# A change to a kernel

A Trainium2 kernel in raw Bass. Each change is traced through the code before it is run; then its result is given, and at the end why.

## The inputs

From the reference program:

~~~python
kernel_name = 'mk_gnn_resnorm_d4_gnn_r64_f66bf6'
~~~

The reference program's inputs, by name, type and shape:

~~~text
x: float32 [100000, 64]
src: int32 [25000]
dst: int32 [25000]
edge_attr_3: float32 [25000, 3]
L0_gnn_Wd1: float32 [3, 64]
L0_gnn_bd1: float32 [64]
L0_gnn_g1: float32 [64]
L0_gnn_b1: float32 [64]
L0_gnn_Wd2: float32 [64, 64]
L0_gnn_bd2: float32 [64]
L0_gnn_g2: float32 [64]
L0_gnn_b2: float32 [64]
L0_gnn_W1: float32 [64, 64]
L0_gnn_W2: float32 [64, 64]
L0_gnn_W3: float32 [64, 64]
L1_gnn_W_l: float32 [64, 64]
L1_gnn_W_r: float32 [64, 64]
L1_gnn_b: float32 [64]
L1_gnn_gamma: float32 [64]
L1_gnn_beta: float32 [64]
L2_gnn_W: float32 [1, 128]
L2_gnn_b: float32 [1]
L3_gnn_W1: float32 [128, 64]
L3_gnn_b1: float32 [128]
L3_gnn_W2: float32 [128, 128]
L3_gnn_b2: float32 [128]
L3_gnn_W3: float32 [64, 128]
L3_gnn_b3: float32 [64]
~~~

## The kernel

This version passes the check below. Parts that the changes do not touch are left out, as marked.

~~~python
import math
import concourse.bass as bass
from concourse import mybir
from contextlib import ExitStack
F32 = mybir.dt.float32
I32 = mybir.dt.int32
BF16 = mybir.dt.bfloat16
F16 = mybir.dt.float16
ALU = mybir.AluOpType
ACT = mybir.ActivationFunctionType
AX = mybir.AxisListType.X
N = 100000
E = 25000
C = 64
H = 128
P = 128
CT = 4
CE = CT * P
ITERS = -(-E // (2 * CE))
EP = ITERS * 2 * CE
NT = EP // P
# ... lines 22 to 32 left out
NODE_PAIRS = D_FULL // 2 + 1
# ... lines 34 to 53 left out
    def ps(self, name, shape, dt=F32):
        return self.ctx.enter_context(self.nc.psum_tensor(f"{self.name}_{name}", shape, dt))
# ... lines 56 to 59 left out
    def pair(self, name):
        return [self.sem(f"{name}0"), self.sem(f"{name}1")]
# ... lines 62 to 67 left out
def groups(ap, n):
    return ap.rearrange("p (n f) -> p n f", n=n)
def over(ap, f):
    return ap.unsqueeze(2).to_broadcast([ap.shape[0], ap.shape[1], f])
# ... lines 72 to 77 left out
        k.ident = k.sb("ident", [P, P])
        k.ones = k.sb("ones", [P, H])
# ... lines 80 to 92 left out
        k.center = k.sb("center", [P, P])
        k.halves = k.sb("halves", [P, 2])
# ... lines 95 to 99 left out
        k.col = k.sb("col", [P, 8])
        k.wcat = k.sb("wcat", [P, C])
        k.wbn = k.sb("wbn", [P, C])
        k.wbn_r = k.sb("wbn_r", [P, P])
# ... lines 104 to 146 left out
def index_stage(nc, k, a):
    Q = NT // 2
    with Stage(nc, "ix") as g:
        ends = g.sb("ends", [Q, 6, 2 * P], I32)
# ... lines 151 to 154 left out
        rest = g.sb("rest", [Q, 2 * P])
        rcut = [g.sb(f"rcut{n}", [Q, 2 * P], BF16) for n in range(3)]
        crow = g.sb("crow", [1, 3, Q + 1]); carry = g.sb("carry", [Q, 1])
# ... lines 158 to 165 left out
        pT = [g.ps(f"pT{h}", [P, 2, 2, Q]) for h in range(2)]
# ... lines 167 to 175 left out
                def load(dst, src):
                    sp.dma_start(dst, src).then_inc(loaded, 16)
                    n_loads.append(1)
# ... lines 179 to 368 left out
def reuse(eng, sem, value):
    if not (isinstance(value, int) and value == 0):
        eng.wait_ge(sem, value)
def last_of(j, b):
    return 2 * j + (b + 1)
# ... lines 374 to 400 left out
def edge_stage(nc, k, a):
    UNITS = 2 * ITERS
    HALF = CE // 2
    with Stage(nc, "mg") as g:
        pair = lambda name, shape, dt=F32: [g.sb(f"{name}{b}", shape, dt) for b in range(2)]
# ... lines 406 to 419 left out
        own, found, place = (g.sb(n, [P, NT]) for n in ("own", "found", "place"))
# ... lines 421 to 432 left out
        with nc.Block() as block:
# ... lines 434 to 549 left out
            def _(act_):
                s = nc.scalar
                def sides(u):
                    act_.wait_ge(y_in[u % 4], 16 * (u // 4 + 1))
                    reuse(act_, e["ranked"], max(0, u - 2))
                    for h in range(2):
                        s.activation(sg[u % 3][h][:, :], y[u % 4][0:100, :], ACT.Sign, scale=32.0,
                                     bias=k.starts[:, h:h + 1]).then_inc(e["sides"], 1)
# ... lines 558 to 576 left out
                for j in range(ITERS):
                    for hf in range(2):
# ... lines 579 to 582 left out
                        s.activation(act[j % 2][hf][:, :], pt[hf][:, 0:HALF], ACT.Gelu, scale=k.col[:, 0:1],
                                     bias=k.col[:, 1:2]).then_inc(e["gelu1"], 1)
# ... lines 585 to 594 left out
                for j in range(ITERS):
                    if j:
                        sides(ITERS + j)
                    for hf in range(2):
                        m = 2 * j + hf
                        act_.wait_ge(e["turned"], m + 1)
                        s.activation(k.z[:, m * HALF:(m + 1) * HALF], pt[hf][:, 0:HALF], ACT.Gelu, scale=k.col[:, 2:3],
                                     bias=k.col[:, 3:4]).then_inc(e["gelu2"], 1)
            @block.vector
            def _(dve):
# ... lines 605 to 628 left out
                def sums(j):
                    for hf in range(2):
                        m = 2 * j + hf
                        dve.wait_ge(e["sq"], m + 1)
                        v.tensor_reduce(out=q[:, m * CT:(m + 1) * CT], in_=groups(zq[hf][:, :], CT), op=ALU.add,
                                        axis=AX).then_inc(e["sumsq"], 1)
# ... lines 635 to 678 left out
                def scale(j):
                    for hf in range(2):
                        m = 2 * j + hf
                        reuse(dve, e["turned"], max(0, m - 1))
                        v.tensor_tensor(groups(zn[hf][:, :], CT), groups(k.z[:, m * HALF:(m + 1) * HALF], CT),
                                        over(q[:, m * CT:(m + 1) * CT], C), ALU.mult).then_inc(e["scaled"], 1)
# ... lines 685 to 705 left out
class NodeLane:
# ... lines 707 to 709 left out
        self.X = [[g.sb(f"nx{w}{b}", [P, F]) for b in range(2)] for w in range(2)]
        self.Z = [g.sb(f"nz{b}", [P, NODE_ROWS // 2 * (P + 1)]) for b in range(2)]
        self.Q = [g.sb(f"nq{b}", [P, F]) for b in range(2)]
        self.ZT = [g.sb(f"nzt{b}", [P, F]) for b in range(2)]
        self.st = [g.sb(f"nst{b}", [P, 3, NODE_ROWS]) for b in range(2)]
        self.pXT = g.ps("pXT", [P, F])
        self.x_in = [g.pair(f"x_in{w}_") for w in range(2)]
# ... lines 717 to 744 left out
    def stored(self, sp):
        rest = 1 if self.first + self.count == NODE_PAIRS else 0
# ... lines 747 to 750 left out
        v, d, G = self.nc.vector, self.d, NODE_ROWS
# ... lines 752 to 821 left out
def attention_stage(nc, k, a):
    with Stage(nc, "at") as g:
        pairs = lambda name, shape, dt=F32: [g.sb(f"{name}{b}", shape, dt) for b in range(2)]
        both = lambda name, shape, dt=F32: [pairs(f"{name}{w}", shape, dt) for w in range(2)]
# ... lines 826 to 829 left out
        XF = pairs("XF", [P, CE])
# ... lines 831 to 834 left out
        S = pairs("S", [P, CE])
        Y = both("Y", [P, 2 * CT * C])
        N1 = pairs("N1", [P, 2 * CT * C])
        Q = pairs("Q", [P, 2 * CT * C])
        Z = pairs("Z", [P, CT * C])
        R = pairs("R", [P, CT * C])
        D = pairs("D", [P, CT * C])
        em = pairs("em", [P, CT * C])
        st = pairs("st", [P, 3, 2 * CT])
# ... lines 844 to 890 left out
                def step(q, r, w, more=True):
                    if q is not None and more:
                        lane.sp_load(sp, q + 1, 1 - w)
                    if r is not None:
                        lane.sp_store(sp, r)
                    edges(q, r)
                    if r is not None:
                        lane.sp_store_turned(sp, r)
# ... lines 899 to 1134 left out
def by_step(eng, step):
# ... lines 1136 to 1143 left out
def ring_uses(q, w, per):
    return per // 2 * q + (per // 2 if w else per)
# ... lines 1146 to 1163 left out
def again(q):
    return not isinstance(q, int) or q >= 2
# ... lines 1166 to 1177 left out
    def step(q, w, more=True):
# ... lines 1179 to 1199 left out
class DenseLane:
    def __init__(self, nc, g, k, n):
        G, F = NODE_ROWS, NODE_ROWS * C
        self.nc, self.k = nc, k
        sb = lambda name, shape: g.sb(f"{name}{n}", shape)
        self.X = [sb(f"X{w}_", [P, F]) for w in range(2)]
        self.X3 = [sb(f"X3{w}_", [P, F]) for w in range(2)]
        self.XF = [sb(f"XF{w}_", [P, F]) for w in range(2)]
        self.U, self.Q, self.T, self.R, self.UF, self.E, self.O, self.ZF = (
            sb(name, [P, F]) for name in ("U", "Q", "T", "R", "UF", "E", "O", "ZF"))
        self.Q4, self.Y = sb("Q4", [P, F]), sb("Y", [P, F])
        self.H1, self.H2 = sb("H1", [P, 2, F]), sb("H2", [P, 2, F])
        self.st = sb("st", [P, 8, G])
# ... lines 1213 to 1215 left out
        self.x_in = [g.sem(f"x_in{n}{w}") for w in range(2)]
# ... lines 1217 to 1283 left out
        e, st, s = self.e, self.st, self.nc.scalar
# ... lines 1285 to 1288 left out
        e, st, s = self.e, self.st, self.nc.scalar
# ... lines 1290 to 1292 left out
        e, G = self.e, NODE_ROWS
# ... lines 1294 to 1314 left out
        e, st, s = self.e, self.st, self.nc.scalar
# ... lines 1316 to 1320 left out
        e, st, s = self.e, self.st, self.nc.scalar
# ... lines 1322 to 1324 left out
        e, G = self.e, NODE_ROWS
# ... lines 1326 to 1391 left out
        e, G = self.e, NODE_ROWS
# ... lines 1393 to 1410 left out
        e, G = self.e, NODE_ROWS
# ... lines 1412 to 1431 left out
        e, st, s = self.e, self.st, self.nc.scalar
# ... lines 1433 to 1436 left out
        e, st, s = self.e, self.st, self.nc.scalar
# ... lines 1438 to 1440 left out
        e, G = self.e, NODE_ROWS
# ... lines 1442 to 1445 left out
class LaneOrder:
# ... lines 1447 to 1468 left out
    def load(self, sp, i, w):
        if not isinstance(i, int) or i < self.count:
            self.lane.sp_load(sp, i, w, i + self.first)
    def store(self, sp, i, out):
        if not isinstance(i, int) or 0 <= i < self.count:
            self.lane.sp_store(sp, i, i + self.first, out)
# ... lines 1475 to 1490 left out
def ends(t):
    return t[:, :].rearrange("p (t w c) -> p t w c", t=CT, w=2)
def mean_stage(nc, k, a):
    with Stage(nc, "me") as g:
        pairs = lambda name, shape, dt=F32: [g.sb(f"{name}{b}", shape, dt) for b in range(2)]
        both = lambda name, shape, dt=F32: [pairs(f"{name}{w}", shape, dt) for w in range(2)]
        W = both("W", [P, CT * C])
        X = both("X", [P, CE])
        S = pairs("S", [C, CE])
# ... lines 1500 to 1524 left out
        with nc.Block() as block:
# ... lines 1526 to 1531 left out
            def _(sp):
                def own_rows(q, w):
                    for b in range(2):
                        if again(q):
                            sp.wait_ge(e["masked"], 2 * q + (b - 3))
                        sp.dma_start(ends(X[w][b])[:, :, 0, :], one(by_chunk(k.d1), 2 * q + b)).then_inc(d1_in[w][b], 16)
# ... lines 1538 to 1596 left out
                def step(q, r, w):
                    if beside(q):
                        lane.act_square(act, q, w)
                    if r is not None:
                        lane.act_flat(act, r, 0)
                        lane.act_flat(act, r, 1)
                    if beside(q):
                        lane.act_dev(act, q)
# ... lines 1605 to 1654 left out
def batch_norm_stage(nc, k):
    with Stage(nc, "bn") as g:
        gw = g.sb("gw", [P, C])
        r = g.sb("r", [1, 8, C])
        pW = g.ps("pW", [P, C]); pR = g.ps("pR", [1, 2, C]); pB = g.ps("pB", [P, C])
        pC = g.ps("pC", [P, 1]); column = g.sem("column")
        prod = g.sem("prod"); steps = g.sem("steps"); ln = g.sem("ln"); fold = g.sem("fold")
        mean, ex2, var, scale, shift = (r[:, n, :] for n in range(5))
        with nc.Block() as block:
            @block.tensor
            def _(pe):
# ... lines 1666 to 1670 left out
                t.matmul(pR[:, 1, :], k.ones[:, 0:1], gw[:, :], start=True, stop=True).then_inc(prod, 1)
                pe.wait_ge(steps, 9)
                for h in range(2):
                    i = t.matmul(pC[C * h:C * h + C, 0:1], shift, k.ones[0:1, 0:1], start=True, stop=True)
                i.then_inc(column, 1)
                pe.wait_ge(fold, 1)
                t.matmul(pB[:, :], k.ones[0:1, :], scale, start=True, stop=True).then_inc(prod, 1)
            @block.scalar
            def _(act):
                act.wait_ge(steps, 5)
                nc.scalar.activation(var, var, ACT.Ln, bias=k.eps[0:1, 0:1]).then_inc(ln, 1)
                act.wait_ge(ln, 1)
                nc.scalar.activation(scale, var, ACT.Exp, scale=-0.5).then_inc(ln, 1)
            @block.vector
            def _(dve):
# ... lines 1686 to 1701 left out
                dve.wait_ge(ln, 2)
# ... lines 1703 to 1705 left out
                v.tensor_tensor(shift, shift, scale, ALU.mult).then_inc(steps, 1)
                dve.wait_ge(steps, 8)
                v.tensor_tensor(shift, shift, beta, ALU.add).then_inc(steps, 1)
                dve.wait_ge(steps, 9)
                v.memset(k.wbn_r[:, :], 0.0).then_inc(steps, 1)
                dve.wait_ge(column, 1)
                v.tensor_copy(k.col[:, 7:8], pC[:, 0:1])
                dve.wait_ge(prod, 4)
                v.tensor_tensor(k.wbn[:, :], k.wcat[:, :], pB[:, :], ALU.mult).then_inc(steps, 1)
                dve.wait_ge(steps, 11)
                v.tensor_copy(k.wbn_r[0:C, 0:C], k.wbn[0:C, :])
                v.tensor_copy(k.wbn_r[C:P, C:P], k.wbn[0:C, :])
def update_stage(nc, k):
    Q2 = NT // 2
    G = 2 * CT
# ... lines 1721 to 1730 stand in the diff
        X2 = pairs("X2", [P, G * C])
        S3 = pairs("S3", [P, CT * C])
        WT = pairs("WT", [P, CT * C])
        st = pairs("st", [P, 5, G])
        sc = pairs("sc", [P, CT])
        dot = g.sb("dot", [P, NT])
        more = g.sb("more", [Q2, 2 * P]); cum = g.sb("cum", [Q2, 2 * P])
        zero = g.sb("zero", [Q2, 2 * P])
# ... lines 1739 to 1761 stand in the diff
                def store(q):
                    for b in range(2):
                        sp.wait_ge(e["norm2"], last_of(q, b))
                        for n in range(2):
                            sp.dma_start(one(by_chunk(k.t2), 2 * q + (b + n * 2 * ITERS)),
# ... lines 1767 to 1780 stand in the diff
                    sp.wait_ge(s3_out[b], 16 * ITERS)
            @block.tensor
# ... lines 1783 to 1789 stand in the diff
                    for n in range(CT // 2):
# ... lines 1791 to 1838 stand in the diff
                s = nc.scalar
                s.preload_act_table_set(LN_EXP)
                def flat(q, b):
# ... lines 1842 to 1855 stand in the diff
                    s.activation(st[b][:, 1, :], st[b][:, 0, :], ACT.Ln, scale=2.0 ** 20).then_inc(e["ln"], 1)
# ... lines 1857 to 1866 stand in the diff
                    reuse(act, e["norm3"], 2 * r)
                    s.activation(st[b][:, 3, :], st[b][:, 2, :], ACT.Ln, scale=1.0 / C, bias=k.eps[:, 0:1])\
                        .then_inc(e["ln2"], 1)
                    s.activation(sc[b][:, :], st[b][:, 2, CT:], ACT.Ln, scale=(1.0 + EPS) / C, bias=k.eps[:, 1:2])\
                        .then_inc(e["ln3"], 1)
                    act.wait_ge(e["ln2"], last_of(r, b))
# ... lines 1873 to 1933 stand in the diff
                    v.tensor_tensor(groups(WT[b][:, :], CT), groups(X2[b][:, 0:CT * C], CT),
                                    k.w_att_d[:, :].unsqueeze(1).to_broadcast([P, CT, C]), ALU.mult)\
                        .then_inc(e["weighed"], 1)
                def dots(r, b):
                    dve.wait_ge(e["weighed"], last_of(r, b))
# ... lines 1939 to 1972 stand in the diff
                dve.wait_ge(e["tail"], 3)
                v.tensor_tensor_scan(left(cum[:, :]), left(more[:, :]), left(zero[:, :]), 1.0, ALU.mult, ALU.add)\
                    .then_inc(e["tail"], 1)
# ... lines 1976 to 1983 stand in the diff
                dve.wait_ge(e["tail"], 7)
# ... lines 1985 to 1991 stand in the diff
def attention2_stage(nc, k):
    Q2 = NT // 2
    G = 2 * CT
    with Stage(nc, "a2") as g:
        ring = lambda name, shape, dt=F32: [g.sb(f"{name}{w}", shape, dt) for w in range(2)]
        rows, dot = k.rows, k.dot
        alpha = g.sb("alpha", [P, NT])
        D = ring("D", [P, G * C])
        WS = ring("WS", [P, G * C])
        S = [g.sb(f"S{b}", [C, CE]) for b in range(2)]
        QY = g.sb("QY", [P, G * C])
        X3 = ring("X3", [P, G * C])
        D3 = ring("D3", [P, G * C])
        st = g.sb("st", [P, 2, G])
        more, ahead, behind, cumf, cumb, pre_f, pre_b, zero, lg, mf, mb, top, ex, sf, sb_, al = (
            g.sb(n, [Q2, 2 * P]) for n in ("more", "ahead", "behind", "cumf", "cumb", "pre_f", "pre_b", "zero",
                                           "lg", "mf", "mb", "top", "ex", "sf", "sb", "al"))
        row_ = {n: g.sb("row_" + n, [1, Q2 + 1]) for n in ("allf", "allb", "addf", "addb", "endf", "endb", "maxf", "maxb",
                                                          "sumf", "sumb")}
        cc = g.sb("cc", [Q2, 4])
        pQ = g.ps("pQ", [Q2, 2 * P])
        pr = [g.ps(f"pr{n}", [1, Q2]) for n in range(2)]
        pc = g.ps("pc", [Q2, 2])
        pA = [g.ps(f"pA{b}", [P, CE]) for b in range(2)]
        pB = [g.ps(f"pB{w}", [P, G * C]) for w in range(2)]
        own_in = g.pair("own_in"); x3_out = g.pair("x3_out"); d3_out = g.pair("d3_out")
        e = {n: g.sem(n) for n in ("starts", "steps", "weighed", "pe_mid", "exped", "alpha", "scaled", "turned",
                                   "summed", "back", "sq", "sumsq", "ln", "dev", "norm", "over")}
        left = lambda ap: ap[:, ::-1]
        with nc.Block() as block:
            @block.sync
            def _(sp):
                def load(q, w, used=True):
                    if used:
                        sp.wait_ge(e["back"], q - 1)
                    sp.dma_start(groups(D[w][:, :], G), one(by_pair(k.d2), q)).then_inc(own_in[w], 16)
                def store(q, w):
                    sp.wait_ge(e["norm"], q + 1)
                    sp.dma_start(one(by_pair(k.x3), q), groups(X3[w][:, :], G)).then_inc(x3_out[w], 16)
                    sp.wait_ge(e["over"], q + 1)
                    sp.dma_start(one(by_pair(k.d3), q), groups(D3[w][:, :], G)).then_inc(d3_out[w], 16)
                load(0, 0, used=False)
                load(1, 1, used=False)
                with sp.Fori(0, ITERS // 2 - 1) as j:
                    for w in range(2):
                        load(2 * j + (w + 2), w)
                        store(2 * j + w, w)
                load(ITERS - 1, 0)
                for q in range(ITERS - 3, ITERS):
                    store(q, q % 2)
# ... lines 2042 to 2045 left out
            def _(pe):
                t = nc.tensor
                pe.wait_ge(e["starts"], 8)
                t.matmul(pr[0][:, :], cumf[:, 2 * P - 1:2 * P], k.ident[0:Q2, 0:Q2], start=True, stop=True)
                t.matmul(pr[1][:, :], cumb[:, 0:1], k.ident[0:Q2, 0:Q2], start=True, stop=True).then_inc(e["pe_mid"], 1)
# ... lines 2051 to 2054 left out
                for base, ends_, rows_in in ((4, (mf, mb), ("maxf", "maxb")), (13, (sf, sb_), ("sumf", "sumb"))):
                    pe.wait_ge(e["steps"], base)
                    t.matmul(pr[0][:, :], ends_[0][:, 2 * P - 1:2 * P], k.ident[0:Q2, 0:Q2], start=True, stop=True)
                    t.matmul(pr[1][:, :], ends_[1][:, 0:1], k.ident[0:Q2, 0:Q2], start=True, stop=True)\
                        .then_inc(e["pe_mid"], 1)
                    pe.wait_ge(e["steps"], base + 4)
                    t.matmul(pc[:, 0:1], row_[rows_in[0]][:, 0:Q2], k.ones[0:1, 0:1], start=True, stop=True)
# ... lines 2062 to 2067 left out
                def turn(q, w):
                    pe.wait_ge(e["scaled"], q + 1)
# ... lines 2070 to 2077 left out
                def back(q, w):
                    pe.wait_ge(own_in[w], ring_uses(q, w, 16))
                    if not isinstance(q, int) or q >= 2:
                        pe.wait_ge(e["norm"], q - 1)
                        pe.wait_ge(e["over"], q - 1)
# ... lines 2083 to 2090 left out
                def step(q, r, w):
                    if q is not None:
                        turn(q, w)
                        back(q, w)
# ... lines 2095 to 2097 left out
            def _(act):
# ... lines 2099 to 2102 left out
                def step(q, r, w):
# ... lines 2104 to 2107 left out
                    s.activation(QY[:, :], pB[w][:, :], ACT.Square).then_inc(e["sq"], 1)
                    act.wait_ge(e["sumsq"], q + 1)
                    reuse(act, e["over"], q)
                    s.activation(st[:, 1, :], st[:, 0, :], ACT.Ln, scale=1.0 / C, bias=k.eps[:, 0:1]).then_inc(e["ln"], 1)
                    act.wait_ge(e["ln"], q + 1)
                    s.activation(st[:, 1, :], st[:, 1, :], ACT.Exp, scale=-0.5).then_inc(e["dev"], 1)
                by_step(act, step)
            @block.vector
            def _(dve):
                v = nc.vector
                v.memset(zero[:, :], 0.0).then_inc(e["starts"], 1)
                v.tensor_scalar(more[:, :], k.lastq[:, :], -1.0, 1.0, ALU.mult, ALU.add).then_inc(e["starts"], 1)
# ... lines 2120 to 2134 left out
                v.tensor_copy(row_["allf"][:, 0:Q2], pr[0][:, :]).then_inc(e["starts"], 1)
                v.tensor_copy(row_["allb"][:, 0:Q2], pr[1][:, :]).then_inc(e["starts"], 1)
# ... lines 2137 to 2149 left out
                def carries(seen, n, maskf, maskb, rowf, rowb, start, op0, op1):
                    dve.wait_ge(e["pe_mid"], seen)
                    v.tensor_copy(row_["endf"][:, 0:Q2], pr[0][:, :]).then_inc(e["steps"], 1)
                    v.tensor_copy(row_["endb"][:, 0:Q2], pr[1][:, :]).then_inc(e["steps"], 1)
# ... lines 2154 to 2156 left out
                    v.tensor_tensor_scan(left(row_[rowb][:, 0:Q2]), left(row_[maskb][:, 0:Q2]),
                                         left(row_["endb"][:, 0:Q2]), start, op0, op1).then_inc(e["steps"], 1)
# ... lines 2159 to 2194 left out
                def scale(q, w):
                    if not isinstance(q, int) or q >= 2:
                        dve.wait_ge(e["turned"], 2 * q - 2)
                    v.tensor_tensor(groups(WS[w][:, :], G), groups(rows[:, bass.ds(q * (G * C), G * C)], G),
                                    over(alpha[:, bass.ds(q * G, G)], C), ALU.mult).then_inc(e["scaled"], 1)
# ... lines 2200 to 2205 left out
                def step(q, r, w):
                    if q is not None:
                        scale(q, w)
                    if r is not None:
                        dve.wait_ge(e["sq"], r + 1)
# ... lines 2211 to 2215 left out
                    if r is not None:
                        dve.wait_ge(e["dev"], r + 1)
                        if not isinstance(r, int) or r >= 2:
                            dve.wait_ge(x3_out[1 - w], ring_uses(r, 1 - w, 16) - 16)
                        v.tensor_tensor(groups(X3[1 - w][:, :], G), groups(pB[1 - w][:, :], G), over(st[:, 1, :], C),
                                        ALU.mult).then_inc(e["norm"], 1)
                    if q is not None:
                        total(q, 1)
                    if r is not None:
                        dve.wait_ge(e["norm"], r + 1)
                        if not isinstance(r, int) or r >= 2:
                            dve.wait_ge(d3_out[1 - w], ring_uses(r, 1 - w, 16) - 16)
# ... lines 2228 to 2230 left out
def gcn1_stage(nc, k, out):
    with Stage(nc, "g1") as g:
        pairs = lambda name, shape, dt=F32: [g.sb(f"{name}{b}", shape, dt) for b in range(2)]
        both = lambda name, shape, dt=F32: [pairs(f"{name}{w}", shape, dt) for w in range(2)]
        W = both("W", [P, CE])
        T = both("T", [P, CE])
# ... lines 2237 to 2247 left out
        with nc.Block() as block:
# ... lines 2249 to 2254 left out
            def _(sp):
                def load(q, w, used=True):
                    for b in range(2):
                        i = 2 * q + b
                        if used:
                            sp.wait_ge(e["turned"], 2 * q + (b - 3))
                        sp.dma_start(ends(W[w][b])[:, :, 1, :], one(by_chunk(k.d3), i)).then_inc(own_in[w][b], 16)
# ... lines 2262 to 2267 left out
                def store(q):
                    for b in range(2):
                        sp.wait_ge(e["relu_s"], last_of(q, b))
                        sp.dma_start(one(by_chunk(k.t4), 2 * q + (b + 2 * ITERS)), groups(HS[b][:, :], CT)).then_inc(hs_out[b], 16)
                    for b in range(2):
                        sp.wait_ge(e["done_d"], last_of(q, b))
                        sp.dma_start(one(by_chunk(k.d4), 2 * q + b), groups(HD[b][:, :], CT)).then_inc(hd_out[b], 16)
                def step(q, w):
                    more = not isinstance(q, int) or q + 2 < ITERS
# ... lines 2277 to 2293 left out
            def _(pe):
                t = nc.tensor
                b1 = k.parts[:, 0:H]
                def turn(q, w, b):
                    pe.wait_ge(got[w][b], ring_count(q, w, 16 * CT))
                    pe.wait_ge(own_in[w][b], ring_count(q, w, 32))
                    reuse(pe, e["flat"], 2 * q)
                    for n in range(CT):
                        i = t.transpose(pA[b][:, n * P:n * P + P], W[w][b][:, n * P:n * P + P], k.ident[:, :])
                    i.then_inc(e["turned"], 1)
# ... lines 2304 to 2347 left out
            def _(act):
                s = nc.scalar
                s.preload_act_table_set(LN_EXP)
                def flat(q, w, b):
                    act.wait_ge(e["turned"], last_of(q, b))
                    if again(q):
                        act.wait_ge(e["product_d"], 2 * q + (b - 3))
                    s.activation(T[w][b][:, :], pA[b][:, :], ACT.Copy).then_inc(e["flat"], 1)
                def relu(q, b):
                    act.wait_ge(e["product_s"], last_of(q, b))
                    reuse(act, hs_out[b], 16 * q)
                    s.activation(HS[b][:, :], pB[b][:, :], ACT.Relu).then_inc(e["relu_s"], 1)
# ... lines 2360 to 2443 left out
def gcn2_stage(nc, k, out):
    with Stage(nc, "g2") as g:
        pairs = lambda name, shape, dt=F32: [g.sb(f"{name}{b}", shape, dt) for b in range(2)]
        both = lambda name, shape, dt=F32: [pairs(f"{name}{w}", shape, dt) for w in range(2)]
# ... lines 2448 to 2451 left out
        S = pairs("S", [P, CE])
# ... lines 2453 to 2465 left out
        with nc.Block() as block:
# ... lines 2467 to 2472 left out
            def _(sp):
# ... lines 2474 to 2482 left out
                def store(q):
                    for b in range(2):
                        sp.wait_ge(e["z_s"], last_of(q, b))
                        sp.dma_start(one(by_chunk(k.t5), 2 * q + (b + 2 * ITERS)), groups(Z[b][:, CT * C:], CT)).then_inc(zs_out[b], 16)
                        sp.wait_ge(e["z_d"], last_of(q, b))
                        sp.dma_start(one(by_chunk(k.d5), 2 * q + b), groups(Z[b][:, 0:CT * C], CT))\
                            .then_inc(zd_out[b], 16)
                def step(q, w):
                    more = not isinstance(q, int) or q + 2 < ITERS
                    if more:
                        own_rows(q + 2, w)
                    beside.load(sp, q + 2, w)
                    store(q)
                    beside.store(sp, q - 2, out)
# ... lines 2497 to 2564 left out
            def _(act):
                s = nc.scalar
                s.preload_act_table_set(LN_EXP)
                def flat(q, b):
                    act.wait_ge(e["turned_s"], last_of(q, b))
                    reuse(act, e["product_s"], 2 * q)
                    reuse(act, e["summed"], 2 * q)
                    s.activation(WF[b][:, :], pS[b][:, :], ACT.Copy).then_inc(e["flat_s"], 1)
# ... lines 2573 to 2640 left out
                def scale(q, b):
                    dve.wait_ge(e["third_d"], last_of(q, b))
                    reuse(dve, zd_out[b], 16 * q)
                    v.tensor_tensor(groups(Z[b][:, 0:CT * C], CT), groups(pD[b][:, 0:CT * C], CT),
                                    over(k.dinv2[:, bass.ds((2 * q + b) * CT, CT)], C), ALU.mult)\
                        .then_inc(e["z_d"], 1)
# ... lines 2647 to 2675 left out
def output_stage(nc, k, out):
    with Stage(nc, "ou") as g:
        pairs = lambda name, shape, dt=F32: [g.sb(f"{name}{b}", shape, dt) for b in range(2)]
        both = lambda name, shape, dt=F32: [pairs(f"{name}{w}", shape, dt) for w in range(2)]
# ... lines 2680 to 2683 left out
        T = pairs("T", [P, CE])
        O = pairs("O", [P, CT * C])
        Q = pairs("Q", [P, CT * C])
        st = pairs("st", [P, 5, CT])
# ... lines 2688 to 2699 left out
        with nc.Block() as block:
# ... lines 2701 to 2733 left out
            def _(sp):
                def load(q, w, used=True):
                    for b in range(2):
                        i = 2 * q + b
                        if used:
                            sp.wait_ge(e["turned"], 2 * q + (b - 3))
                        sp.dma_start(ends(W[w][b])[:, :, 1, :], one(by_chunk(k.d5), i)).then_inc(own_in[w][b], 16)
# ... lines 2741 to 2746 left out
                def rest(q, w):
# ... lines 2748 to 2752 left out
                def step(q, w):
                    more = not isinstance(q, int) or q + 2 < ITERS
                    if more:
                        load(q + 2, w)
                    beside.load(sp, q + 2, w)
                    if more:
                        row_in(q + 2, w)
                    beside.store(sp, q - 2, out)
# ... lines 2761 to 2772 left out
            def _(pe):
# ... lines 2774 to 2776 left out
                def turn(q, w, b):
# ... lines 2778 to 2818 left out
            def _(act):
                s = nc.scalar
                s.preload_act_table_set(LN_EXP)
                def flat(q, b):
                    act.wait_ge(e["turned"], last_of(q, b))
                    reuse(act, e["totals"], 2 * q)
                    s.activation(T[b][C:P, :], pA[b][C:P, :], ACT.Copy).then_inc(e["flat"], 1)
# ... lines 2826 to 2959 left out
def dense_stage(nc, k, out):
    G = NODE_ROWS
    with Stage(nc, "de") as g:
# ... lines 2963 to 2968 left out
        pairs = (D_FULL + 1 - BLOCKS_BESIDE) // 2
# ... lines 2970 to 2981 left out
        with nc.Block() as block:
# ... lines 2983 to 3003 left out
                def step(q, w):
                    pool.wait_ge(staged, q + 1)
                    gather(q, w, 0)
                    if not isinstance(q, int) or q < ITERS - 1:
                        stage_columns(nc, cols, 1 - w, k.pos, staged, q + 1)
                    gather(q, w, 1)
# ... lines 3010 to 3018 left out
            def _(sp):
                def load(i, w):
                    a.sp_load(sp, i, w, 2 * i + BLOCKS_BESIDE)
                    b.sp_load(sp, i, w, 2 * i + (BLOCKS_BESIDE + 1))
                def store(i):
                    a.sp_store(sp, i, 2 * i + BLOCKS_BESIDE, out)
                    if isinstance(i, int) and i == pairs - 1:
                        sp.wait_ge(a.o_out, 16 * pairs)
                    b.sp_store(sp, i, 2 * i + (BLOCKS_BESIDE + 1), out)
# ... lines 3028 to 3129 left out
            def _(dve):
# ... lines 3131 to 3169 left out
                def dots(q):
# ... lines 3171 to 3223 left out
~~~

## The check

Each version is built for the chip and then run in the instruction-level simulator with its race detector on. The run must end, and the outputs must be finite and agree with the reference within bounds. A version can fail by a data race, a semaphore race, a deadlock, NaN or inf, wrong values, a read of memory that it has not written, or a refusal by the build. The simulator fills memory that was never written with NaN and refuses most reads of bytes that still belong to an earlier tile.

## Change 1, to the kernel above

~~~diff
--- before.py
+++ after.py
@@ -1721,10 +1721,10 @@
     with Stage(nc, "up") as g:
         pairs = lambda name, shape, dt=F32: [g.sb(f"{name}{b}", shape, dt) for b in range(2)]
         both = lambda name, shape, dt=F32: [pairs(f"{name}{w}", shape, dt) for w in range(2)]
-        X = both("X", [P, CE])
-        R = both("R", [P, CT * C])
+        X = [pairs(f"X{w}_", [P, CE]) for w in range(4)]
+        R = [pairs(f"R{w}_", [P, CT * C]) for w in range(4)]
         XF = pairs("XF", [P, 6 * P])
-        U = pairs("U", [P, G * C])
+        U = both("U", [P, G * C])
         Q = pairs("Q", [P, G * C])
         T = pairs("T", [P, G * C])
         QY = pairs("QY", [P, G * C])
@@ -1739,23 +1739,37 @@
         crow = g.sb("crow", [1, 4, Q2 + 1])
         dq = k.att_d
         pX = [g.ps(f"pX{b}", [P, 2 * CE]) for b in range(2)]
-        pU = [g.ps(f"pU{b}", [P, G * C]) for b in range(2)]
-        Y = pairs("Y", [P, G * C])
-        pT = g.ps("pT", [Q2, 1])
-        x_in = [g.pair(f"x_in{w}_") for w in range(2)]
+        pU = [[g.ps(f"pU{w}{b}", [P, G * C]) for b in range(2)] for w in range(2)]
+        Y = both("Y", [P, G * C])
+        pT = pX[1][0:Q2, 0:1]
+        x_in = [g.pair(f"x_in{w}_") for w in range(4)]
         x2_out = g.pair("x2_out"); s3_out = g.pair("s3_out")
         names = ("turned", "flat", "product", "relu", "sq", "sums", "clamped", "ln", "inv", "upright", "scaled", "mixed",
                  "sq2", "sumsq2", "ln2", "dev2", "ln3", "dev3", "norm2", "norm3", "weighed", "dot", "passed", "tail_pe",
                  "tail", "ready")
         e = {n: g.sem(n) for n in names}
+        def filled(q, w):
+            return 12 * q + (48 - 12 * w)
+        def in_three(eng, step):
+            assert ITERS % 4 == 1
+            step(0, None, None, 0)
+            step(1, 0, None, 1)
+            step(2, 1, 0, 2)
+            step(3, 2, 1, 3)
+            with eng.Fori(0, ITERS // 4 - 1) as j:
+                for w in range(4):
+                    step(4 * j + (w + 4), 4 * j + (w + 3), 4 * j + (w + 2), w)
+            step(ITERS - 1, ITERS - 2, ITERS - 3, 0)
+            step(None, ITERS - 1, ITERS - 2, 1)
+            step(None, None, ITERS - 1, 2)
         with nc.Block() as block:
             @block.sync
             def _(sp):
-                def load(q, w, used=True):
+                def load(q, w):
                     for b in range(2):
                         i = 2 * q + b
-                        if used:
-                            sp.wait_ge(e["mixed"], 2 * q + (b - 3))
+                        if not isinstance(q, int) or q >= 4:
+                            sp.wait_ge(e["mixed"], 2 * q + (b - 7))
                         sp.dma_start(ends(X[w][b])[:, :, 0, :], one(by_chunk(k.d1), i)).then_inc(x_in[w][b], 16)
                         sp.dma_start(ends(X[w][b])[:, :, 1, :], one(by_chunk(k.agg), i)).then_inc(x_in[w][b], 16)
                         sp.dma_start(groups(R[w][b][:, :], CT), one(by_chunk(k.t1), i + 2 * ITERS)).then_inc(x_in[w][b], 16)
@@ -1767,14 +1781,14 @@
                                          groups(X2[b][:, n * CT * C:(n + 1) * CT * C], CT)).then_inc(x2_out[b], 16)
                         sp.wait_ge(e["norm3"], last_of(q, b))
                         sp.dma_start(one(by_chunk(k.t3), 2 * q + (b + 2 * ITERS)), groups(S3[b][:, :], CT)).then_inc(s3_out[b], 16)
-                for q in range(2):
-                    load(q, q, used=False)
-                with sp.Fori(0, ITERS // 2 - 1) as j:
-                    for w in range(2):
-                        load(2 * j + (w + 2), w)
-                        store(2 * j + w)
+                for q in range(4):
+                    load(q, q)
+                with sp.Fori(0, ITERS // 4 - 1) as j:
+                    for w in range(4):
+                        load(4 * j + (w + 4), w)
+                        store(4 * j + w)
                 load(ITERS - 1, 0)
-                for q in range(ITERS - 3, ITERS):
+                for q in range(ITERS - 5, ITERS):
                     store(q)
                 for b in range(2):
                     sp.wait_ge(x2_out[b], 32 * ITERS)
@@ -1783,7 +1797,7 @@
             def _(pe):
                 t = nc.tensor
                 def turn(q, w, b):
-                    pe.wait_ge(x_in[w][b], ring_uses(q, w, 48))
+                    pe.wait_ge(x_in[w][b], filled(q, w))
                     reuse(pe, e["flat"], 2 * q)
                     for n in range(CT):
                         t.transpose(pX[b][:, n * P:n * P + P], X[w][b][:, n * P:n * P + P], k.ident[:, :])
@@ -1791,48 +1805,53 @@
                         i = t.transpose(pX[b][:, (CT + n) * P:(CT + n) * P + P], R[w][b][:, n * P:n * P + P],
                                         k.ident[:, :])
                     i.then_inc(e["turned"], 1)
-                def product(q, b):
+                def product(q, w, b):
                     pe.wait_ge(e["flat"], last_of(q, b))
-                    reuse(pe, e["scaled"], 2 * q)
+                    if again(q):
+                        pe.wait_ge(e["scaled"], 2 * q + (b - 3))
                     own = XF[b][:, 0:CE].rearrange("p (j h e) -> p h j e", h=2, e=P)
+                    to = pU[w % 2][b]
                     for h in range(2):
-                        t.matmul(groups(pU[b][C * h:C * h + C, 0:2 * P], 2), k.wbn[:, :], own[:, h, :, :],
+                        t.matmul(groups(to[C * h:C * h + C, 0:2 * P], 2), k.wbn[:, :], own[:, h, :, :],
                                  start=True, stop=True)
-                    t.matmul(pU[b][:, 2 * P:4 * P], k.wbn_r[:, :], XF[b][:, CE:CE + 2 * P], start=True, stop=True)\
+                    t.matmul(to[:, 2 * P:4 * P], k.wbn_r[:, :], XF[b][:, CE:CE + 2 * P], start=True, stop=True)\
                         .then_inc(e["product"], 1)
-                def sums(q, b):
-                    pe.wait_ge(e["sq"], last_of(q, b))
+                def sums(r, x, b):
+                    pe.wait_ge(e["sq"], last_of(r, b))
                     for n in range(CT):
-                        i = t.matmul(pU[b][:, 2 * n:2 * n + 2], Q[b][:, n * P:n * P + P], k.halves[:, :],
+                        i = t.matmul(pU[x % 2][b][:, 2 * n:2 * n + 2], Q[b][:, n * P:n * P + P], k.halves[:, :],
                                      start=True, stop=True)
                     i.then_inc(e["sums"], 1)
-                def upright(q, b):
-                    pe.wait_ge(e["clamped"], last_of(q, b))
+                def upright(r, x, b):
+                    pe.wait_ge(e["clamped"], last_of(r, b))
                     for n in range(CT):
-                        i = t.matmul(pU[b][:, n * P:n * P + P], U[b][:, n * P:n * P + P], k.center[:, :],
+                        i = t.matmul(pU[x % 2][b][:, n * P:n * P + P], U[x % 2][b][:, n * P:n * P + P], k.center[:, :],
                                      start=True, stop=True)
                     i.then_inc(e["upright"], 1)
-                def step(q, r, w):
+                def step(q, r, s, w):
+                    for b in range(2):
+                        if q is not None:
+                            turn(q, w, b)
+                        if r is not None:
+                            sums(r, w + 3, b)
+                    if r is not None:
+                        upright(r, w + 3, 0)
+                        upright(r, w + 3, 1)
                     if q is not None:
-                        turn(q, w, 0)
-                        turn(q, w, 1)
-                        product(q, 0)
-                        product(q, 1)
-                        for b in range(2):
-                            sums(q, b)
-                            upright(q, b)
-                by_step(pe, step)
+                        product(q, w, 0)
+                        product(q, w, 1)
+                in_three(pe, step)
                 pe.wait_ge(e["dot"], 2 * ITERS)
                 for h in range(2):
                     i = t.transpose(pX[0][0:Q2, h * P:h * P + P],
                                     dot[:, :].rearrange("p (q h) -> p h q", h=2)[:, h, :], k.ident[:, :])
                 i.then_inc(e["tail_pe"], 1)
                 pe.wait_ge(e["tail"], 5)
-                t.matmul(pU[0][0:1, 0:Q2], dq[:, 0:1], k.ident[0:Q2, 0:Q2], start=True, stop=True)
-                t.matmul(pU[1][0:1, 0:Q2], cum[:, 0:1], k.ident[0:Q2, 0:Q2], start=True, stop=True)\
+                t.matmul(pU[0][0][0:1, 0:Q2], dq[:, 0:1], k.ident[0:Q2, 0:Q2], start=True, stop=True)
+                t.matmul(pU[0][1][0:1, 0:Q2], cum[:, 0:1], k.ident[0:Q2, 0:Q2], start=True, stop=True)\
                     .then_inc(e["tail_pe"], 1)
                 pe.wait_ge(e["tail"], 8)
-                t.matmul(pT[:, :], crow[:, 2, 1:Q2 + 1], k.ones[0:1, 0:1], start=True, stop=True)\
+                t.matmul(pT, crow[:, 2, 1:Q2 + 1], k.ones[0:1, 0:1], start=True, stop=True)\
                     .then_inc(e["tail_pe"], 1)
             @block.scalar
             def _(act):
@@ -1842,14 +1861,15 @@
                     act.wait_ge(e["turned"], last_of(q, b))
                     reuse(act, e["product"], 2 * q)
                     s.activation(XF[b][:, :], pX[b][:, 0:6 * P], ACT.Copy).then_inc(e["flat"], 1)
-                def relu(q, b):
+                def relu(q, w, b):
                     act.wait_ge(e["product"], last_of(q, b))
-                    reuse(act, e["upright"], 2 * q)
-                    s.activation(U[b][:, :], pU[b][:, :], ACT.Relu, bias=k.col[:, 7:8]).then_inc(e["relu"], 1)
-                def square(q, b):
+                    if again(q):
+                        act.wait_ge(e["upright"], 2 * q + (b - 3))
+                    s.activation(U[w % 2][b][:, :], pU[w % 2][b][:, :], ACT.Relu, bias=k.col[:, 7:8]).then_inc(e["relu"], 1)
+                def square(q, w, b):
                     act.wait_ge(e["relu"], last_of(q, b))
                     reuse(act, e["sums"], 2 * q)
-                    s.activation(Q[b][:, :], U[b][:, :], ACT.Square).then_inc(e["sq"], 1)
+                    s.activation(Q[b][:, :], U[w % 2][b][:, :], ACT.Square).then_inc(e["sq"], 1)
                 def inverse(q, b):
                     act.wait_ge(e["clamped"], last_of(q, b))
                     reuse(act, e["scaled"], 2 * q)
@@ -1857,10 +1877,10 @@
                     act.wait_ge(e["ln"], last_of(q, b))
                     s.activation(st[b][:, 1, :], st[b][:, 1, :], ACT.Exp, scale=-0.5, bias=k.eps[:, 2:3])\
                         .then_inc(e["inv"], 1)
-                def square2(r, b):
+                def square2(r, x, b):
                     act.wait_ge(e["mixed"], last_of(r, b))
                     reuse(act, e["sumsq2"], 2 * r)
-                    s.activation(QY[b][:, :], Y[b][:, :], ACT.Square).then_inc(e["sq2"], 1)
+                    s.activation(QY[b][:, :], Y[x % 2][b][:, :], ACT.Square).then_inc(e["sq2"], 1)
                 def dev(r, b):
                     act.wait_ge(e["sumsq2"], last_of(r, b))
                     reuse(act, e["norm2"], 2 * r)
@@ -1873,61 +1893,57 @@
                     s.activation(st[b][:, 3, :], st[b][:, 3, :], ACT.Exp, scale=-0.5).then_inc(e["dev2"], 1)
                     act.wait_ge(e["ln3"], last_of(r, b))
                     s.activation(sc[b][:, :], sc[b][:, :], ACT.Exp, scale=-0.5).then_inc(e["dev3"], 1)
-                def step(q, r, w):
-                    if q is not None:
-                        flat(q, 0)
-                        flat(q, 1)
-                    if r is not None:
-                        square2(r, 0)
-                    if q is not None:
-                        relu(q, 0)
-                        square(q, 0)
-                    if r is not None:
-                        square2(r, 1)
-                    if q is not None:
-                        relu(q, 1)
-                        square(q, 1)
-                    if r is not None:
-                        dev(r, 0)
-                    if q is not None:
-                        inverse(q, 0)
-                    if r is not None:
-                        dev(r, 1)
-                    if q is not None:
-                        inverse(q, 1)
-                by_step(act, step)
+                def step(q, r, s, w):
+                    for b in range(2):
+                        if s is not None:
+                            square2(s, w + 2, b)
+                    for b in range(2):
+                        if q is not None:
+                            flat(q, b)
+                        if s is not None:
+                            dev(s, b)
+                    for b in range(2):
+                        if r is not None:
+                            inverse(r, b)
+                    for b in range(2):
+                        if q is not None:
+                            relu(q, w, b)
+                            square(q, w, b)
+                in_three(act, step)
             @block.vector
             def _(dve):
                 v = nc.vector
-                def clamp(q, b):
-                    dve.wait_ge(e["sums"], last_of(q, b))
-                    reuse(dve, e["ln"], 2 * q)
-                    v.tensor_scalar(st[b][:, 0, :], pU[b][:, 0:G], 1e-24, None, ALU.max).then_inc(e["clamped"], 1)
-                def scale(q, b):
-                    dve.wait_ge(e["upright"], last_of(q, b))
-                    dve.wait_ge(e["inv"], last_of(q, b))
-                    reuse(dve, e["mixed"], 2 * q)
-                    v.tensor_tensor(groups(T[b][:, :], G), groups(pU[b][:, :], G), over(st[b][:, 1, :], C), ALU.mult)\
-                        .then_inc(e["scaled"], 1)
-                def mix(q, w, b):
-                    dve.wait_ge(e["scaled"], last_of(q, b))
-                    reuse(dve, e["sq2"], 2 * q)
-                    v.tensor_tensor(groups(Y[b][:, 0:CT * C], CT), groups(T[b][:, 0:CT * C], CT),
-                                    ends(X[w][b])[:, :, 0, :], ALU.add)
-                    v.tensor_tensor(Y[b][:, CT * C:], T[b][:, CT * C:], R[w][b][:, :], ALU.add).then_inc(e["mixed"], 1)
+                def clamp(r, x, b):
+                    dve.wait_ge(e["sums"], last_of(r, b))
+                    reuse(dve, e["ln"], 2 * r)
+                    v.tensor_scalar(st[b][:, 0, :], pU[x % 2][b][:, 0:G], 1e-24, None, ALU.max).then_inc(e["clamped"], 1)
+                def scale(r, x, b):
+                    dve.wait_ge(e["upright"], last_of(r, b))
+                    dve.wait_ge(e["inv"], last_of(r, b))
+                    reuse(dve, e["mixed"], 2 * r)
+                    v.tensor_tensor(groups(T[b][:, :], G), groups(pU[x % 2][b][:, :], G), over(st[b][:, 1, :], C),
+                                    ALU.mult).then_inc(e["scaled"], 1)
+                def mix(r, x, b):
+                    dve.wait_ge(e["scaled"], last_of(r, b))
+                    if again(r):
+                        dve.wait_ge(e["sq2"], 2 * r + (b - 3))
+                    to, own, rest = Y[x % 2][b], X[x % 4][b], R[x % 4][b]
+                    v.tensor_tensor(groups(to[:, 0:CT * C], CT), groups(T[b][:, 0:CT * C], CT),
+                                    ends(own)[:, :, 0, :], ALU.add)
+                    v.tensor_tensor(to[:, CT * C:], T[b][:, CT * C:], rest[:, :], ALU.add).then_inc(e["mixed"], 1)
                 def sumsq2(r, b):
                     dve.wait_ge(e["sq2"], last_of(r, b))
                     reuse(dve, e["ln3"], 2 * r)
                     v.tensor_reduce(out=st[b][:, 2, :], in_=groups(QY[b][:, :], G), op=ALU.add, axis=AX)\
                         .then_inc(e["sumsq2"], 1)
-                def norm(r, b):
+                def norm(r, x, b):
                     dve.wait_ge(e["dev2"], last_of(r, b))
                     reuse(dve, x2_out[b], 32 * r)
-                    v.tensor_tensor(groups(X2[b][:, :], G), groups(Y[b][:, :], G), over(st[b][:, 3, :], C), ALU.mult)\
+                    v.tensor_tensor(groups(X2[b][:, :], G), groups(Y[x % 2][b][:, :], G), over(st[b][:, 3, :], C), ALU.mult)\
                         .then_inc(e["norm2"], 1)
                     dve.wait_ge(e["dev3"], last_of(r, b))
                     reuse(dve, s3_out[b], 16 * r)
-                    v.tensor_tensor(groups(S3[b][:, :], CT), groups(Y[b][:, CT * C:], CT), over(sc[b][:, :], C), ALU.mult)\
+                    v.tensor_tensor(groups(S3[b][:, :], CT), groups(Y[x % 2][b][:, CT * C:], CT), over(sc[b][:, :], C), ALU.mult)\
                         .then_inc(e["norm3"], 1)
                 def weigh(r, b):
                     dve.wait_ge(e["norm2"], last_of(r, b))
@@ -1939,34 +1955,28 @@
                     dve.sem_inc(e["passed"], 1)
                     v.tensor_reduce(out=dot[:, bass.ds((2 * r + b) * CT, CT)], in_=groups(WT[b][:, :], CT),
                                     op=ALU.add, axis=AX).then_inc(e["dot"], 1)
-                def step(q, r, w):
-                    if r is not None:
-                        sumsq2(r, 0)
-                    if q is not None:
-                        clamp(q, 0)
-                    if r is not None:
-                        sumsq2(r, 1)
-                    if q is not None:
-                        clamp(q, 1)
-                    if r is not None:
-                        norm(r, 0)
-                        weigh(r, 0)
-                    if q is not None:
-                        scale(q, 0)
-                        mix(q, w, 0)
-                    if r is not None:
-                        norm(r, 1)
-                        weigh(r, 1)
-                        dots(r, 0)
-                    if q is not None:
-                        scale(q, 1)
-                        mix(q, w, 1)
-                    if r is not None:
-                        dots(r, 1)
+                def step(q, r, s, w):
+                    for b in range(2):
+                        if r is not None:
+                            clamp(r, w + 3, b)
+                        if s is not None:
+                            sumsq2(s, b)
+                    for b in range(2):
+                        if s is not None:
+                            norm(s, w + 2, b)
+                        if r is not None:
+                            scale(r, w + 3, b)
+                            mix(r, w + 3, b)
+                    for b in range(2):
+                        if s is not None:
+                            weigh(s, b)
+                    for b in range(2):
+                        if s is not None:
+                            dots(s, b)
                 v.memset(zero[:, :], 0.0)
                 v.memset(crow[:, 2, Q2:Q2 + 1], 0.0)
                 v.tensor_scalar(more[:, :], k.lastq[:, :], -1.0, 1.0, ALU.mult, ALU.add).then_inc(e["tail"], 1)
-                by_step(dve, step)
+                in_three(dve, step)
                 left = lambda ap: ap[:, ::-1]
                 dve.wait_ge(e["tail_pe"], 1)
                 v.tensor_tensor(dq[:, :], pX[0][0:Q2, 0:2 * P], k.lastq[:, :], ALU.mult).then_inc(e["tail"], 2)
@@ -1976,8 +1986,8 @@
                 v.tensor_tensor_scan(left(dq[:, :]), left(more[:, :]), left(dq[:, :]), 0.0, ALU.mult, ALU.add)\
                     .then_inc(e["tail"], 1)
                 dve.wait_ge(e["tail_pe"], 2)
-                v.tensor_copy(crow[:, 0, 0:Q2], pU[0][0:1, 0:Q2])
-                v.tensor_copy(crow[:, 1, 0:Q2], pU[1][0:1, 0:Q2]).then_inc(e["tail"], 1)
+                v.tensor_copy(crow[:, 0, 0:Q2], pU[0][0][0:1, 0:Q2])
+                v.tensor_copy(crow[:, 1, 0:Q2], pU[0][1][0:1, 0:Q2]).then_inc(e["tail"], 1)
                 dve.wait_ge(e["tail"], 6)
                 v.tensor_tensor_scan(left(crow[:, 2, 0:Q2]), left(crow[:, 1, 0:Q2]), left(crow[:, 0, 0:Q2]), 0.0,
                                      ALU.mult, ALU.add).then_inc(e["tail"], 1)
@@ -1985,7 +1995,7 @@
                 v.tensor_scalar(dq[:, :], dq[:, :], k.b_att[0:Q2, 0:1], None, ALU.add).then_inc(e["tail"], 1)
                 dve.wait_ge(e["tail"], 8)
                 dve.wait_ge(e["tail_pe"], 3)
-                v.tensor_copy(more[:, 0:1], pT[:, :]).then_inc(e["tail"], 1)
+                v.tensor_copy(more[:, 0:1], pT).then_inc(e["tail"], 1)
                 dve.wait_ge(e["tail"], 9)
                 v.scalar_tensor_tensor(dq[:, :], cum[:, :], more[:, 0:1], dq[:, :], ALU.mult, ALU.add)\
                     .then_inc(e["ready"], 1)
~~~

### Trace

1. Hunks, all in `update_stage`.
- `X`, `R` become 4 deep; `U`, `Y` 2 deep.
- `pU` becomes 2×2 PSUM tensors; `pT` aliases `pX[1][0:Q2, 0:1]`; `x_in` has 4 pairs; `filled` and `in_three` are new.
- SP: load waits `mixed >= 2q+b-7`; loops run in fours.
- PE: `turn` uses `filled`; `product`, `sums`, `upright` index `pU` and `U` by ring; new order.
- ACT: `relu`, `square`, `square2` are ring-indexed; new order.
- DVE: `clamp`, `scale`, `mix`, `norm` are ring-indexed; new order; tail operands renamed.

2. Constants. CE=512, ITERS=ceil(25000/1024)=25, 25%4=1, NT=200, Q2=100, G=8. `Fori(0, 5)` gives q=4..23, then q=24 with w=0. SP stores 0..19 in the loop and 20..24 after it. Step n handles q=n, r=n-1, s=n-2 with w=n%4, including n=25 (w=1) and n=26 (w=2). `w+3` ≡ r and `w+2` ≡ s mod 4, so the ring indices match.

3. PSUM. `pX` [P,1024] fp32 is 4 KiB, 2 banks each, 4 in all. `pU` [P,512] is one bank each, 4 in all. Total 8, which fits because `pT` is now an alias. SBUF growth per partition: `X` 4×2 KiB, `R` 4×1 KiB, `U` 2×2 KiB, `Y` 2×2 KiB, 20 KiB; the persistent `k` allocations are left out, so no total can be formed. Names: `X0_0`.., `U00`.., `Y00`.., `pU00`.., distinct from `X20`, `X21` of `pairs("X2")`.

4. `filled(q, w) = 12q + 48 - 12w`. For q=4j+w this is 48(j+1): q=0 gives 48, q=5 gives 96, q=24 gives 336 = 7×48. Three DMAs of 16 per use. The next load of a slot waits for `mixed` of the current use, so only one use is in flight per semaphore.

5. Load reuse: `mixed >= 2q+b-7` = last_of(q-4, b). For q=4: 1 and 2. `mix(q-4,b)` follows `turn(q-4,b)` through flat, product, scaled. Closed. SP issues load(q) before store(q-4); load needs mix(q-4), and `norm(q-4)` needs the stores of q-5, issued earlier. No cycle.

6. Deadlock within step n. PE: turn(q,0), sums(r,0), turn(q,1), sums(r,1), upright(r,·), product(q,·). ACT: square2(s,·), flat(q,0), dev(s,0), flat(q,1), dev(s,1), inverse(r,·), relu/square(q,·). DVE: clamp(r,0), sumsq2(s,0), clamp(r,1), sumsq2(s,1), norm(s,0), scale/mix(r,0), norm(s,1), scale/mix(r,1), weigh, dots. `turn` needs `flat >= 2q`, previous step. `sums(r)` needs `sq` of the previous step. `clamp` needs sums, and `ln >= 2r` from inverse(r-1), previous step. `square2(s)` needs mix(s) and `sumsq2 >= 2s`, both previous step. `dev(s,0)` needs sumsq2(s,0), behind clamp(r,0), behind sums(r,0): available. `inverse(r)` needs clamped and `scaled >= 2r`, previous step. `product(q)` needs flat and `scaled >= 2q+b-3` = last_of(q-2,b), previous step. `square(q)` needs `sums >= 2q`, same step's sums(r,1), issued before product. Every wait is met. Increments per semaphore keep the order (i,0),(i,1) on one engine.

7. `pU[q%2][b]` chain: product(q) → relu (waits `product`) → square (waits `relu`) → sums (waits `sq`) → clamp (waits `sums`) → upright (waits `clamped`) → scale (waits `upright`) → product(q+2) (waits `scaled`). The Trainium skill, "PSUM — Partial Sum Buffer", requires two engines to stay off one bank × quadrant at once; each link is a semaphore and each tensor holds its own bank. `pX[b]`: turn waits `flat >= 2q`, flat waits `turned`.

8. `U[q%2][b]`: relu(q) waits `upright >= last_of(q-2,b)`, which follows sums, which follows square(q-2). `Q[b]`: `sums >= 2q`. `XF[b]`: `product >= 2q`. `T[b]`: `mixed >= 2r`. `st` rows: row 0 by `ln >= 2r`, row 1 by `scaled >= 2r`, row 2 by `ln3 >= 2s`, row 3 by `norm2`, `sc` by `norm3`. Closed.

9. `Y[r%2][b]`: mix(r,b) overwrites what square2(r-2,b) and norm(r-2,b) read. The first is covered by `sq2 >= 2r+b-3`. The second is the same engine, one step earlier: both the `norm2` and the `norm3` instruction read `Y`. Is their completion known? mix(r,b) waits `scaled >= last_of(r,b)`, an increment on completion of a later DVE instruction, in step r+1, while norm(r-2) ran in step r. In the passing code the guard was of the same form, with norm(r,b) before scale and mix. Independently of that: norm(r-1,0), earlier in step r+1, waits `s3_out >= 16(r-1)` and `x2_out >= 32(r-1)` for b=0, and norm(r-1,1) for b=1; those stores of r-2 waited `norm2` and `norm3` at last_of(r-2,b). Both precede mix(r,b), so the semaphore chain closes it. Read side: norm(s,b) waits `dev2`, behind sumsq2, sq2, `mixed`.

10. `WT[b]` and `X2[b]`. weigh(s,b) waits `norm2 >= last_of`; its remaining lines (1933 region) are partly unprinted. Does weigh(s,b) overwrite `WT[b]` under dots(s-1,b)? Old order per b: dots(r-1,b), then norm(r,b), weigh(r,b) waiting `norm2`. New order: dots(s-1,b), norm(s,b), weigh(s,b) with the same wait on `norm2 >= last_of(s,b)`, the completion of a DVE instruction queued after the reduce; the PSUM page states VectorE queues are strict FIFO. `X2[b]`: norm(s,b) overwrites what weigh(s-1,b) read; dots(s-1,b) waited `weighed >= last_of(s-1,b)` before it. Closed by that wait. dots(s,b) reads `WT[b]` after `weighed`. The `passed` increment stays once per dots in index order; no printed line waits on it.

11. Tail. PE waits `dot >= 50`, which follows the last scale, mix and flat through the chains above, so `pX[0]` and `pU[0][·]` are free: `pU[0][b]` last read by scale(24,b), upstream of dots(24,b) via mixed, sq2, dev2, norm2, weighed. `pT` sits in the first bank of `pX[1]`, last read by flat(24,1); PE waited `flat >= 50` in product(24,1). `pT` is an AP of 100 partitions × 1 fp32 from partition 0, written with `start=True`, read after `tail_pe >= 3`. Legal for PE and DVE.

12. Values. product, relu, sums and upright use `pU[q%2]` and `U[q%2]` for one q consistently; mix reads `X[r%4]`, `R[r%4]`, still intact since load(r+4) waits `mixed`. Prologue waits: `again(q)` skips q<2, first uses of each ring slot; `reuse` at `2*0` is skipped. q=2, b=0 waits value 1. Inside `Fori`, expressions such as `12*q + (48-12*w)` are register-plus-constant forms. In ACT's `step` the parameter `s` shadows `nc.scalar` only locally; `flat`, `dev`, `square2` close over the outer `s`. `pX[1][0:Q2, 0:1]` is only an index, no instruction.

13. Weighing. No fault appears in the printed lines. The riskiest new access is mix(r,b) overwriting `Y[r%2][b]`, closed by `dve.wait_ge(e["sq2"], 2 * r + (b - 3))` and the `x2_out`/`s3_out` waits in `norm`. Residual risk lies in the 20 KiB SBUF growth against an unknown total, register use of the longer loop bodies, and the same-engine reuse of `WT`. The version is forecast to pass.

Verdict before the run: it passes the check (chance of passing: 80 in 100).

### Result

The version passed the check. It also gave the right result on a Trainium2 chip.

## Why change 1 passed

A near version failed with a data race:

~~~text
PsumBankConflict: PSUM bank conflict (core 0): Activation READ(up_pX0) and the earlier PE WRITE(up_pX0) both use PSUM bank 1, partitions 0-31, and nothing orders them: the earlier instruction is PE instruction #3364 and engine Activation is only synchronized with PE instructions through #3354.
Prior Instruction I-8699 :  PE Matmult out=[dt.float32@up_pX0_set+774:[[1024, 128], [1, 2]]] in=[dt.float32@halves_set:[[2, 128], [1, 2]], dt.float32@up_Q0_set+384:[[512, 128], [1, 128]]] start_tensor_calc=True stop_tensor_calc=True tile_size=(128, 128) tile_position=(0, 0)  update:S[up_sums]++1
[cut]
~~~

From that version to this one (the hunks that bear on the fault; 2 others are left out):

~~~diff
--- before.py
+++ after.py
@@ -1741,5 +1741,4 @@
         pX = [g.ps(f"pX{b}", [P, 2 * CE]) for b in range(2)]
         pU = [[g.ps(f"pU{w}{b}", [P, G * C]) for b in range(2)] for w in range(2)]
-        row_sums = [pX[b][:, 6 * P:6 * P + G] for b in range(2)]
         Y = both("Y", [P, G * C])
         pT = pX[1][0:Q2, 0:1]
@@ -1818,13 +1817,12 @@
                     t.matmul(to[:, 2 * P:4 * P], k.wbn_r[:, :], XF[b][:, CE:CE + 2 * P], start=True, stop=True)\
                         .then_inc(e["product"], 1)
-                def sums(r, b):
+                def sums(r, x, b):
                     pe.wait_ge(e["sq"], last_of(r, b))
-                    reuse(pe, e["clamped"], 2 * r)
                     for n in range(CT):
-                        i = t.matmul(row_sums[b][:, 2 * n:2 * n + 2], Q[b][:, n * P:n * P + P], k.halves[:, :],
+                        i = t.matmul(pU[x % 2][b][:, 2 * n:2 * n + 2], Q[b][:, n * P:n * P + P], k.halves[:, :],
                                      start=True, stop=True)
                     i.then_inc(e["sums"], 1)
                 def upright(r, x, b):
-                    pe.wait_ge(e["relu"], last_of(r, b))
+                    pe.wait_ge(e["clamped"], last_of(r, b))
                     for n in range(CT):
                         i = t.matmul(pU[x % 2][b][:, n * P:n * P + P], U[x % 2][b][:, n * P:n * P + P], k.center[:, :],
@@ -1832,10 +1830,10 @@
                     i.then_inc(e["upright"], 1)
                 def step(q, r, s, w):
-                    if q is not None:
-                        turn(q, w, 0)
-                        turn(q, w, 1)
+                    for b in range(2):
+                        if q is not None:
+                            turn(q, w, b)
+                        if r is not None:
+                            sums(r, w + 3, b)
                     if r is not None:
-                        sums(r, 0)
-                        sums(r, 1)
                         upright(r, w + 3, 0)
                         upright(r, w + 3, 1)
~~~

The weak spot is the PSUM target of `sums`. The rule comes from the Trainium skill, "PSUM — Partial Sum Buffer": two engines on one bank × quadrant collide even at different addresses, so PSUM is guarded by bank.

The near version put `row_sums` at `pX[b][:, 6 * P:6 * P + G]`, columns 768 to 775, in the bank of columns 512 to 1023. `flat` reads `pX[b][:, 0:6 * P]`, which reaches into that bank. The message's write at `up_pX0_set+774`, from `up_Q0_set+384`, is `n=3` of `sums` for `b=0`: 768+6 and 3×128.

The Activation read is `flat` for `b=0`, the only printed ScalarE read of `pX[0]`; it waits on `turned` and `product`, not on `sums`. That `sums` waited on `sq` and `clamped`, not on `flat`. The gap from #3354 to #3364 is 10, which fits the 6 transposes of `turn(q, w, 1)` plus 4 matmuls.

The passing version writes `pU[x % 2][b][:, 2 * n:2 * n + 2]`, a tensor of one whole bank. `pe.wait_ge(e["sq"], last_of(r, b))` puts the write after `square`, hence after `relu` has read that bank. `pe.wait_ge(e["clamped"], last_of(r, b))` holds `upright` until VectorE has read the sums. Four `pU` banks and four `pX` banks make 8, because `pT` aliases `pX[1]`, written after the loop.

The trace in hindsight. The forecast was right. Step 7 decided it, with the semaphore chain on `pU[q%2][b]`; step 3 counted the 8 banks.

Step 9, "Both precede mix(r,b)": `norm(r-1,1)` follows `mix(r,0)`. Each `norm(r-1,b)` precedes its own `mix(r,b)`, which suffices.

Step 10, "partly unprinted": `weigh` is printed whole, the `norm2` wait and the `tensor_tensor` into `WT[b]`.

Step 13 ranked `Y` as riskiest; the near version broke on the PSUM bank of `sums`.

Step 3 rested on left-out `k` allocations. The build settles the 20 KiB SBUF growth and register use; the check raised nothing on the reuse of `WT`.

To carry over. When a software pipeline is deepened and PSUM tensors are doubled or aliased to fit 8 banks, map each matmul output to its 2 KiB bank and list every other engine's access to that bank, whatever the columns. Each such pair that shares a 32-partition quadrant needs a semaphore chain in the new step order.
